# A change to a kernel

A Trainium2 kernel in raw Bass. Each change is traced through the code before it is run; then its result is given, and at the end why.

## The kernel

This version passes the check below. Parts that the changes do not touch are left out, as marked.

~~~python
from contextlib import ExitStack
import concourse.bass as bass
from concourse import mybir
F32 = mybir.dt.float32
I32 = mybir.dt.int32
ALU = mybir.AluOpType
ACT = mybir.ActivationFunctionType
AX = mybir.AxisListType
P = 128
TB = 68
GT = 4
BIG = 1e38
FAR = float(1 << 20)
def egat_kernel(nc, x, src, dst, edge_attr, W_ni, W_nj, W_fij, W_node, attn, bias, out):
    N, D = x.shape
    E = src.shape[0]
    L, H, _ = attn.shape
    HD = H * D
    C = D + 1
    HC = H * C
    K = C + 2 * D
    DST0, EF0 = C, C + D
    NB = -(-E // (P * TB))
    NB += NB % 2
    T = NB * TB
    NP = NB // 2
    NG = TB // GT
    FULL = E // T
    REST = E - FULL * T
    NQ = 125
    NCOL = N // NQ
    M = H + D
    assert NQ * NCOL == N and TB % GT == 0 and HD == P and FULL < P and E < P * T
    SLOPE = 0.2
    PAD = P * T - E
    PADR = 98
    assert PAD * D % PADR == 0 and PAD * D // PADR <= TB * HC
    nf_tab = nc.dram_tensor("nf_tab", (N, C), F32, kind="Internal").ap()
    ef_tab = nc.dram_tensor("ef_tab", (P * T, D), F32, kind="Internal").ap()
    edge_first = nc.dram_tensor("edge_first", (P * T, D), F32, kind="Internal").ap()
    u_tab = nc.dram_tensor("u_tab", (P * T, HC), F32, kind="Internal").ap()
    m_tab = nc.dram_tensor("m_tab", (P * T, H), F32, kind="Internal").ap()
    dst_tab = nc.dram_tensor("dst_tab", (P, T), F32, kind="Internal").ap()
    run_tab = nc.dram_tensor("run_tab", (N + 1, 1), F32, kind="Internal").ap()
    ef_blk = ef_tab.rearrange("(p t) d -> p (t d)", t=T)
    first_blk = edge_first.rearrange("(p t) d -> p (t d)", t=T)
    u_blk = u_tab.rearrange("(p t) c -> p (t c)", t=T)
    m_blk = m_tab.rearrange("(p t) h -> p (t h)", t=T)
    with ExitStack() as ctx:
        def sb(name, shape, dt=F32):
            return ctx.enter_context(nc.sbuf_tensor(name, shape, dt))
        def ps(name, shape):
            return ctx.enter_context(nc.psum_tensor(name, shape, F32))
        def sem(name):
            return ctx.enter_context(nc.semaphore(name))
        rows = [sb(f"rows{s}", [P, TB * K]) for s in range(2)]
        rows3 = [r[:, :].rearrange("p (t k) -> p t k", k=K) for r in rows]
        first_st = sb("first_st", [P, TB * D])
        ef_st = sb("ef_st", [P, TB * D])
        ef_new = [sb(f"ef_new{s}", [P, TB * D]) for s in range(2)]
        U = [sb(f"U{s}", [P, TB * HC]) for s in range(2)]
# ... lines 62 to 77 left out
        nf3 = nf[:, :].rearrange("q (b c) -> q b c", c=C)
        x_sb = sb("x_sb", [NQ, NCOL * D])
        w_edge = sb("w_edge", [K, HD])
        w_out = sb("w_out", [P, M])
# ... lines 82 to 85 left out
        has_edge = sb("has_edge", [NQ, NCOL])
        d1_idx = sb("d1_idx", [P, 1], I32)
        joined = sb("joined", [P, P])
        apart = sb("apart", [P, P])
        end_get = sb("end_get", [P, 1], I32)
# ... lines 91 to 95 left out
        m_in = sb("m_in", [P, H])
# ... lines 97 to 102 left out
        rden = sb("rden", [NQ, NCOL * H])
# ... lines 104 to 106 left out
        n_ps = ps("n_ps", [P, 2 * GT * P])
        z4 = U[0][0:NQ, 0:NCOL * HC].rearrange("q (b h c) -> q b h c", h=H, c=C)
        s4 = U[1][0:NQ, 0:NCOL * HD].rearrange("q (b h d) -> q b h d", h=H, d=D)
        dcol = U[0][:, 0:T + 1].bitcast(I32)
        dcolf = U[1][:, 0:T + 1]
        xmp = jw[:, 0:P].bitcast(I32)
        first_f, next_f, node_f, part_f = (rden[:, a * NCOL:(a + 1) * NCOL] for a in range(4))
        mean = m_spread[0:NQ, 0:NCOL]
        var = m_spread[0:NQ, NCOL:2 * NCOL]
        xc = ef_new[0][0:NQ, 0:NCOL * D].rearrange("q (b d) -> q b d", d=D)
        xsq = ef_new[1][0:NQ, 0:NCOL * D].rearrange("q (b d) -> q b d", d=D)
        x3 = x_sb[:, :].rearrange("q (b d) -> q b d", d=D)
        first3 = first_st[:, :].rearrange("p (t d) -> p t d", d=D)
        sc3 = [a[:, :].rearrange("p (t h) -> p t h", h=H) for a in sc]
        mx3 = [a[:, :].rearrange("p (t h) -> p t h", h=H) for a in mx]
        zeroed = sem("zeroed")
# ... lines 123 to 126 left out
        prep = sem("prep")
        lasts_t = sem("lasts_t")
        rooted = sem("rooted")
        dst_out = sem("dst_out")
        chunk_idx = sem("chunk_idx")
        chunk_in = [sem(f"chunk_in{s}") for s in range(2)]
        counted = sem("counted")
        run_out = sem("run_out")
        run_in = sem("run_in")
        run_end_in = sem("run_end_in")
        first_zero = sem("first_zero")
        nf_ready = sem("nf_ready")
        tab_out = sem("tab_out")
        w_in = sem("w_in")
# ... lines 141 to 156 left out
        ef_out = [sem(f"ef_out{s}") for s in range(2)]
# ... lines 158 to 162 left out
        u_out = [sem(f"u_out{s}") for s in range(2)]
        sliced = sem("sliced")
        normed = sem("normed")
# ... lines 166 to 171 left out
        u_in_ready = sem("u_in_ready")
        j_exp2 = sem("j_exp2")
        u_fixed = sem("u_fixed")
        z_in = sem("z_in")
        nd = sem("nd")
        s_turned = sem("s_turned")
        sT_ready = sem("sT_ready")
        n_ready = sem("n_ready")
        x_out = sem("x_out")
        passed = {e: sem(f"passed_{e}") for e in ("sp", "pool", "pe")}
        EFI = (16, 32)
        UI = (32, 16)
        DB = NQ
        AHEAD = 2
        HEAD = (NG + 1) // 2
        LEAKY_EVERY = 16
        def steps(i, span, last, turn, edges, scores):
            for jj in span:
                for stage, q in ((turn, jj + AHEAD), (edges, jj + 1), (scores, jj)):
                    for m in (2 * q, 2 * q + 1):
                        if m >= 0 and not (last and m >= 2 * NG):
                            stage(i + m // (2 * NG), m // NG % 2, m % NG)
        part_groups = [5, 4, 4, 2, NG - 15]
        part_of = [a for a, n in enumerate(part_groups) for _ in range(n)]
        groups = [range(g, min(g + GT, NCOL)) for g in range(0, NCOL, GT)]
        JS, NS = 11, 4
        WI = 16 * (4 + 2 * H)
        with nc.Block() as block:
            @block.sync
            def _(eng):
                eng.wait_ge(zeroed, 3)
                eng.dma_start(dcol[0:FULL, 1:T + 1],
                              dst[0:FULL * T].rearrange("(p t) -> p t", t=T)).then_inc(dst_in, 16)
                eng.dma_start(dcol[FULL:FULL + 1, 1:REST + 1],
                              dst[FULL * T:E].rearrange("(p t) -> p t", p=1)).then_inc(dst_in, 16)
# ... lines 207 to 209 left out
                eng.dma_start(src_sb[0:FULL, :],
                              src[0:FULL * T].rearrange("(p t) -> p t", t=T)).then_inc(src_in, 16)
                eng.dma_start(src_sb[FULL:FULL + 1, 0:REST],
                              src[FULL * T:E].rearrange("(p t) -> p t", p=1)).then_inc(src_in, 16)
                eng.dma_start(x_sb[:, :],
                              x.rearrange("(q b) d -> q (b d)", b=NCOL)).then_inc(x_in, 16)
                eng.wait_ge(prep, 1)
                eng.dma_start(dst_tab[:, :], U[1][:, 1:T + 1]).then_inc(dst_out, 16)
                eng.dma_start(ef_tab[0:FULL * T, :].rearrange("(p t) d -> p (t d)", t=T),
                              edge_attr[0:FULL * T, :].rearrange("(p t) d -> p (t d)", t=T)
                              ).then_inc(ef_out[0], 16)
                eng.dma_start(ef_tab[FULL * T:E, :], edge_attr[FULL * T:E, :]
                              ).then_inc(ef_out[1], 16)
                eng.wait_ge(prep, 12)
                eng.dma_start(run_tab[0:N, :].rearrange("(q b) o -> q (b o)", b=NCOL),
                              rden[:, 0:NCOL]).then_inc(run_out, 16)
                eng.dma_start(run_tab[N:N + 1, :], u_end[0:1, 0:1]).then_inc(run_out, 16)
                eng.wait_ge(run_out, 32)
                eng.dma_start(rden[:, NCOL:2 * NCOL],
                              run_tab[1:N + 1, :].rearrange("(q b) o -> q (b o)", b=NCOL)
                              ).then_inc(run_in, 16)
                eng.wait_ge(zeroed, 6)
                w = TB * HC
                eng.dma_start(first_blk[:, 0:w], U[0][:, :]).then_inc(u_out[0], 16)
                eng.dma_start(first_blk[:, w:2 * w], U[0][:, :]).then_inc(u_out[0], 16)
                eng.dma_start(first_blk[:, 2 * w:T * D], U[1][:, 0:T * D - 2 * w]
                              ).then_inc(u_out[1], 16)
                eng.dma_start(ef_tab[E:P * T, :].rearrange("a d -> (a d)")
                              .rearrange("(r w) -> r w", r=PADR),
                              U[1][0:PADR, 0:PAD * D // PADR]).then_inc(ef_out[1], 16)
                eng.wait_ge(u_out[0], UI[0])
                eng.wait_ge(u_out[1], UI[1])
                eng.wait_ge(ef_out[1], EFI[1])
                eng.sem_inc(first_zero, 1)
                with eng.Fori(0, L, 1) as l:
                    eng.wait_ge(w_used, l + 1)
                    eng.wait_ge(o_ready, l * (NB * NG) + 2)
                    eng.sem_inc(passed["sp"], 1)
                    lw = bass.ds(l, 1)
                    def one(ap):
                        return ap.rearrange("a b c -> (a b) c")
# ... lines 251 to 257 left out
                                      allow_slow_non_contiguous=True).then_inc(w_in, 16)
                        eng.dma_start(w_node[h * D:(h + 1) * D, :],
                                      one(W_node[lw, :, h * D:(h + 1) * D])).then_inc(w_in, 16)
                    eng.wait_ge(nf_ready, l + 1)
                    eng.dma_start(nf_tab.rearrange("(q b) c -> q (b c)", b=NCOL), nf[:, :]
                                  ).then_inc(tab_out, 16)
                    eng.wait_ge(ef_out[0], l * (16 * NP) + EFI[0])
                    eng.sem_inc(passed["sp"], 1)
                    eng.wait_ge(ef_out[1], l * (16 * NP) + EFI[1])
                    eng.wait_ge(first_out, l * (16 * NCOL) + 16 * NCOL)
                    eng.sem_inc(passed["sp"], 1)
                    def load(k, col):
                        eng.wait_ge(ef_spread, k)
                        eng.dma_start(ef_st[:, :], ef_blk[:, bass.ds(col, TB * D)]
                                      ).then_inc(ef_in, 16)
                        eng.wait_ge(dst_spread, k * D)
                        eng.dma_start(first_st[:, :], first_blk[:, bass.ds(col, TB * D)]
                                      ).then_inc(first_in, 16)
                    def store(k, b):
                        s = k[1]
                        eng.wait_ge(sums_done, k[0] * HC + (l + (HC + 1)))
                        eng.dma_start(u_blk[:, bass.ds(b * (TB * HC), TB * HC)], U[s][:, :]
                                      ).then_inc(u_out[s], 16)
                        eng.dma_start(m_blk[:, bass.ds(b * (TB * H), TB * H)], mx[s][:, H:]
                                      ).then_inc(u_out[s], 16)
                    load(l * NB + 1, 0)
                    load(l * NB + 2, TB * D)
                    with eng.Fori(0, NP - 1, 1) as i:
                        for s in range(2):
                            k = l * NB + i * 2 + s
                            load(k + 3, (i * 2 + (s + 2)) * (TB * D))
                            store((k, s), i * 2 + s)
                    for s in range(2):
                        store((l * NB + (NB - 2 + s), s), NB - 2 + s)
                eng.wait_ge(nf_ready, L + 2)
                eng.dma_start(out.rearrange("(q b) d -> q (b d)", b=NCOL), x_sb[:, :]
                              ).then_inc(x_out, 16)
                eng.wait_ge(x_out, 16)
                eng.wait_ge(ef_out[0], EFI[0] + 16 * NP * L)
                eng.wait_ge(ef_out[1], EFI[1] + 16 * NP * L)
            @block.gpsimd
            def _(eng):
# ... lines 300 to 303 left out
                eng.iota(end_get[:, :], pattern=[[0, 1]], base=0, channel_multiplier=T
                         ).then_inc(made, 1)
                eng.wait_ge(dst_out, 16)
                eng.wait_ge(chunk_idx, 1)
                for b in range(NCOL):
                    if b >= 2:
                        eng.wait_ge(counted, b - 1)
                    eng.indirect_dma_start(rows[b % 2][0:NQ, 0:T], None, dst_tab[:, :],
                                           bass.IndirectOffsetOnAxis(
                                               ap=last_idx[:, b:b + 1], axis=0)
                                           ).then_inc(chunk_in[b % 2], 16)
                eng.wait_ge(run_out, 32)
                eng.wait_ge(prep, 13)
                eng.indirect_dma_start(m_in[:, 0:1], None, run_tab[:, :],
                                       bass.IndirectOffsetOnAxis(ap=d1_idx[:, 0:1], axis=0)
                                       ).then_inc(run_end_in, 16)
                eng.wait_ge(prep, 30)
                eng.wait_ge(src_in, 32)
                eng.wait_ge(first_zero, 1)
                with eng.Fori(0, L, 1) as l:
                    eng.wait_ge(nf_ready, l + 1)
                    eng.sem_inc(passed["pool"], 1)
                    for b in range(NCOL):
                        eng.indirect_dma_start(edge_first[:, :],
                                               bass.IndirectOffsetOnAxis(
                                                   ap=first_idx[:, b:b + 1], axis=0),
                                               nf[:, b * C:b * C + D], None,
# ... lines 331 to 372 left out
                    for b in range(NCOL):
                        eng.indirect_dma_start(U[0][0:NQ, b * HC:(b + 1) * HC], None,
                                               u_tab[:, :],
                                               bass.IndirectOffsetOnAxis(
                                                   ap=last_idx[:, b:b + 1], axis=0)
                                               ).then_inc(z_in, 16)
            @block.tensor
            def _(eng):
                eng.wait_ge(prep, 3)
# ... lines 382 to 385 left out
                with eng.Fori(0, L, 1) as l:
# ... lines 387 to 403 left out
                    def edges(i, s, g):
                        n, y = (l * NB + i * 2 + s) * NG + g, (s * NG + g) % 2
                        eng.wait_ge(xT_ready, n + 3)
                        eng.wait_ge(lr_ready, n + 1)
                        eng.matmul(f_ps[y][:, :], w_edge[:, :], xT[y][0:K, :],
                                   start=True, stop=True).then_inc(f_ready, 1)
                    def scores(i, s, g):
                        n, y = (l * NB + i * 2 + s) * NG + g, (s * NG + g) % 2
                        eng.wait_ge(lr_ready, n + 3)
                        eng.wait_ge(sc_ready, n * 2 + 2)
                        for u in range(GT):
                            mm = eng.matmul(o_ps[y][:, u * M:(u + 1) * M],
                                            lr[y][:, u * P:(u + 1) * P], w_out[:, :],
                                            start=True, stop=True)
                        mm.then_inc(o_ready, 1)
# ... lines 419 to 431 left out
                    mm.then_inc(jw_turned, 1)
                    eng.wait_ge(j, l * JS + 5)
                    for h in range(H):
                        mm = eng.matmul(o_ps[0][:, h * C:(h + 1) * C],
                                        jwT[:, h * P:(h + 1) * P],
                                        U3[1][:, TB - 1, h * C:(h + 1) * C],
                                        start=True, stop=True)
                    mm.then_inc(u_in_ready, 1)
                    eng.wait_ge(nd, l * NS + 3)
                    def node_turn(n):
                        if n >= 2:
                            eng.wait_ge(sT_ready, l * len(groups) + (n - 1))
                        for u, b in enumerate(groups[n]):
                            mm = eng.transpose(xT_ps[n % 2][:, u * DB:(u + 1) * DB],
                                               U[1][0:NQ, b * HD:(b + 1) * HD],
                                               ident[0:NQ, 0:NQ])
                        mm.then_inc(s_turned, 1)
                    node_turn(0)
                    for n in range(len(groups)):
                        if n + 1 < len(groups):
                            node_turn(n + 1)
                        eng.wait_ge(sT_ready, l * len(groups) + (n + 1))
                        for u, b in enumerate(groups[n]):
                            mm = eng.matmul(n_ps[0:NQ, b * D:(b + 1) * D],
                                            xT[n % 2][:, u * DB:(u + 1) * DB], w_mean[:, :],
                                            start=True, stop=True)
                        mm.then_inc(n_ready, 1)
            @block.scalar
            def _(eng):
                eng.sem_inc(xT_ready, 2)
                eng.sem_inc(sc_ready, 4)
                eng.sem_inc(ef_spread, 1)
                eng.wait_ge(normed, 5)
                eng.activation(var, var, ACT.Sqrt).then_inc(rooted, 1)
                with eng.Fori(0, L, 1) as l:
                    def spread(k, s):
                        eng.wait_ge(ef_in, k * 16 + 16)
                        eng.wait_ge(turned, k * NG + NG)
                        eng.activation(rows3[s][:, :, EF0:K],
                                       ef_st[:, :].rearrange("p (t d) -> p t d", d=D),
                                       ACT.Copy).then_inc(ef_spread, 1)
                    def take_xT(i, s, g):
                        n, y = (l * NB + i * 2 + s) * NG + g, (s * NG + g) % 2
                        eng.wait_ge(turned, n + 2 * NG + 1)
                        eng.wait_ge(f_ready, n + 1)
                        eng.activation(xT[y][0:K, :], xT_ps[y][0:K, :], ACT.Copy
                                       ).then_inc(xT_ready, 1)
                    def weigh(k):
                        eng.wait_ge(expo_done, k * 3 + 3)
                        eng.activation(wts[:, :, :], expo[:, :, :], ACT.Exp).then_inc(wts_ready, 1)
                    def lower(i, s, g, first):
                        if s == 0 and g == 2 and not first:
                            weigh(l * NB + i * 2 - 1)
                        n, y = (l * NB + i * 2 + s) * NG + g, (s * NG + g) % 2
                        eng.wait_ge(f_ready, n + 3)
                        eng.wait_ge(lr_ready, n + 1)
                        eng.activation(f_low[y][:, :], f_ps[y][:, :], ACT.Copy, scale=SLOPE
                                       ).then_inc(f_low_ready, 1)
# ... lines 490 to 535 left out
            def _(eng):
                def wide(ap, shape):
                    return ap.broadcast_to(shape)
                eng.memset(dcol, N).then_inc(zeroed, 1)
                eng.memset(src_sb[:, :], 0).then_inc(zeroed, 1)
                eng.wait_ge(zeroed, 2)
                eng.memset(dcol[0:1, 0:1], -1).then_inc(zeroed, 1)
                eng.memset(u_end[:, :], float(E)).then_inc(zeroed, 1)
                eng.sem_inc(lr_ready, 2)
                eng.sem_inc(prod_done, 4)
                eng.sem_inc(dst_spread, D)
                eng.wait_ge(dst_in, 48)
                eng.tensor_copy(dcolf, dcol).then_inc(prep, 1)
                eng.wait_ge(made, 3)
                eng.tensor_scalar(ident[:, :], xmp, 0.0, None, ALU.is_equal).then_inc(prep, 1)
                eng.wait_ge(prep, 1)
                eng.tensor_copy(jwT[:, 0:P], wide(dcolf[:, T:T + 1], [P, P])).then_inc(prep, 1)
                eng.tensor_tensor(same[:, :], dcolf[:, 1:T + 1], dcolf[:, 0:T], ALU.is_equal
                                  ).then_inc(prep, 1)
# ... lines 555 to 569 left out
                eng.tensor_copy(last_idx[:, :], part_f).then_inc(chunk_idx, 1)
                eng.tensor_scalar(jwT[:, P:2 * P], xmp, 0.0, None, ALU.is_lt).then_inc(prep, 1)
                eng.wait_ge(prep, 9)
                eng.scalar_tensor_tensor(joined[:, :], f_ps[0][:, 0:P], dcolf[:, 1:2],
                                         jwT[:, P:2 * P], ALU.is_equal, ALU.mult
                                         ).then_inc(prep, 1)
                eng.wait_ge(prep, 10)
                eng.tensor_scalar(apart[:, :], joined[:, :], -1.0, BIG, ALU.add, ALU.mult
                                  ).then_inc(prep, 1)
                for b in range(NCOL):
                    eng.wait_ge(chunk_in[b % 2], 16 * (b // 2 + 1))
                    eng.tensor_scalar(U[0][0:NQ, (b % 2) * T:(b % 2 + 1) * T],
                                      rows[b % 2][0:NQ, 0:T], node_f[:, b:b + 1], None,
                                      ALU.is_lt, ALU.add, accum_out=first_f[:, b:b + 1]
                                      ).then_inc(counted, 1)
                eng.wait_ge(counted, NCOL)
                eng.scalar_tensor_tensor(first_f, part_f, float(T), first_f, ALU.mult, ALU.add
                                         ).then_inc(prep, 1)
                eng.tensor_scalar(d1_idx[:, :], dcolf[:, 1:2], 1.0, float(N), ALU.add, ALU.min
                                  ).then_inc(prep, 1)
                eng.wait_ge(dst_out, 16)
                eng.tensor_copy(m_in[:, 1:2], end_get[:, :]).then_inc(prep, 1)
                eng.tensor_scalar(m_in[:, 2:3], dcolf[:, 1:2], float(N - 1), None, ALU.min
                                  ).then_inc(prep, 1)
                eng.wait_ge(prep, 15)
                eng.memset(U[0][:, :], 0.0).then_inc(zeroed, 1)
                eng.memset(U[1][:, :], 0.0).then_inc(zeroed, 1)
                eng.wait_ge(x_in, 16)
                wide_q = [NQ, NCOL, D]
                eng.tensor_reduce(mean, x3, AX.X, ALU.add).then_inc(normed, 1)
                eng.wait_ge(normed, 1)
                eng.tensor_scalar(mean, mean, 1.0 / D, None, ALU.mult).then_inc(normed, 1)
                eng.wait_ge(normed, 2)
                mean_w = wide(mean.rearrange("q (b o) -> q b o", o=1), wide_q)
                var_w = wide(var.rearrange("q (b o) -> q b o", o=1), wide_q)
                eng.tensor_tensor(xc, x3, mean_w, ALU.subtract).then_inc(normed, 1)
                eng.wait_ge(normed, 3)
                eng.tensor_tensor(xsq, xc, xc, ALU.mult).then_inc(normed, 1)
                eng.wait_ge(normed, 4)
                eng.tensor_reduce(var, xsq, AX.X, ALU.add).then_inc(prep, 1)
                eng.wait_ge(prep, 16)
                eng.tensor_scalar(var, var, 1.0 / D, 1e-5, ALU.mult, ALU.add).then_inc(normed, 1)
                eng.wait_ge(rooted, 1)
                eng.reciprocal(var, var).then_inc(normed, 1)
                eng.wait_ge(normed, 6)
                eng.tensor_tensor(xc, xc, var_w, ALU.mult).then_inc(normed, 1)
                eng.wait_ge(normed, 7)
                eng.memset(nf3[:, :, D:C], 1.0)
                eng.tensor_scalar(nf3[:, :, 0:D], xc, 0.0, None, ALU.max).then_inc(nf_ready, 1)
                eng.memset(w_out[:, :], 0.0).then_inc(prep, 1)
                eng.wait_ge(prep, 17)
                eng.tensor_reduce(w_out[:, H:M], ident[:, :].rearrange("p (h d) -> p d h", d=D),
                                  AX.X, ALU.add).then_inc(prep, 1)
                eng.wait_ge(prep, 18)
                eng.tensor_scalar(w_out[:, H:M], w_out[:, H:M], 1.0 / H, None, ALU.mult
                                  ).then_inc(w_used, 1)
                eng.wait_ge(run_in, 16)
                eng.wait_ge(run_end_in, 16)
                eng.tensor_tensor(has_edge[:, :], first_f, next_f, ALU.is_lt).then_inc(prep, 1)
                eng.wait_ge(prep, 19)
                eng.scalar_tensor_tensor(last_idx[:, :], next_f, -1.0, has_edge[:, :],
                                         ALU.add, ALU.mult).then_inc(prep, 1)
                eng.tensor_scalar(part_f, has_edge[:, :], -FAR, FAR, ALU.mult, ALU.add
                                  ).then_inc(prep, 1)
                eng.wait_ge(prep, 21)
                eng.tensor_tensor(first_idx[:, :], part_f, first_f, ALU.add).then_inc(prep, 1)
                col, here = m_end[:, 0:1], m_end[:, 1:2]
                eng.scalar_tensor_tensor(col, m_in[:, 0:1], -1.0, m_in[:, 1:2],
                                         ALU.add, ALU.subtract).then_inc(prep, 1)
                eng.wait_ge(prep, 23)
                eng.tensor_scalar(here, col, 0.0, None, ALU.is_ge).then_inc(prep, 1)
                eng.wait_ge(prep, 24)
                eng.scalar_tensor_tensor(here, col, float(T), here, ALU.is_lt, ALU.mult
                                         ).then_inc(prep, 1)
                eng.wait_ge(prep, 25)
                eng.tensor_tensor(m_end[:, 2:3], col, here, ALU.mult).then_inc(prep, 1)
                eng.tensor_scalar(m_end[:, 3:4], here, -FAR, FAR, ALU.mult, ALU.add
                                  ).then_inc(prep, 1)
                eng.wait_ge(prep, 27)
                eng.tensor_tensor(end_get[:, :], m_in[:, 1:2], m_end[:, 2:3], ALU.add
                                  ).then_inc(prep, 1)
                eng.scalar_tensor_tensor(end_put[:, :], m_in[:, 0:1], -1.0, m_end[:, 3:4],
                                         ALU.add, ALU.add).then_inc(prep, 1)
                eng.tensor_copy(d1_idx[:, :], m_in[:, 2:3]).then_inc(prep, 1)
                eng.wait_ge(prep, 30)
                with eng.Fori(0, L, 1) as l:
                    eng.wait_ge(w_in, l * WI + WI)
                    eng.tensor_scalar(w_mean[:, :], w_node[:, :], 1.0 / H, None, ALU.mult
# ... lines 658 to 660 left out
                    def slice_b(k, col, s):
                        eng.tensor_copy(same_b[s][:, :], same[:, bass.ds(col, TB)]
                                        ).then_inc(sliced, 1)
                        eng.tensor_copy(cut_b[s][:, :], cut[:, bass.ds(col, TB)]
                                        ).then_inc(sliced, 1)
                    def spread_dst(k, s, first):
                        eng.wait_ge(first_in, k * 16 + 16)
                        eng.wait_ge(turned, k * NG + NG)
                        eng.wait_ge(sliced, k * 2 + 2)
                        eng.wait_ge(dst_spread, k * D + D)
                        for d in range(D):
                            before = (nf_d1[:, d:d + 1] if first
                                      else rows3[1 - s][:, TB - 1, DST0 + d:DST0 + d + 1])
                            eng.tensor_tensor_scan(rows3[s][:, :, DST0 + d], same_b[s][:, :],
                                                   first3[:, :, d], before,
                                                   ALU.mult, ALU.add).then_inc(dst_spread, 1)
                    def leaky2(n):
                        for y in range(2):
                            eng.wait_ge(f_low_ready, n + (y + 1))
                            eng.wait_ge(o_ready, n + (y + 1))
                            eng.tensor_tensor(lr[y][:, :], f_ps[y][:, :], f_low[y][:, :], ALU.max
                                              ).then_inc(lr_ready, 1)
# ... lines 683 to 781 left out
                    eng.tensor_tensor(u_in3, o_ps[0][:, 0:HC].rearrange("p (h c) -> p h c", h=H),
                                      w_j[0], ALU.mult).then_inc(j, 1)
                    eng.tensor_tensor(u_end3, u_end3, w_j[1], ALU.mult).then_inc(j, 1)
                    eng.wait_ge(j, l * JS + 10)
                    eng.tensor_tensor(u_end[:, :], u_end[:, :], u_in[:, :], ALU.add
                                      ).then_inc(j, 1)
                    eng.wait_ge(z_in, l * (16 * NCOL) + 16 * NCOL)
                    rden3 = rden[:, :].rearrange("q (b h) -> q b h", h=H)
                    eng.reciprocal(rden3, z4[:, :, :, D]).then_inc(nd, 1)
                    eng.wait_ge(nd, l * NS + 1)
                    eng.tensor_tensor(rden3, rden3,
                                      wide(has_edge[:, :].rearrange("q (b o) -> q b o", o=1),
                                           [NQ, NCOL, H]), ALU.mult).then_inc(nd, 1)
                    eng.wait_ge(nd, l * NS + 2)
                    eng.tensor_tensor(s4, z4[:, :, :, 0:D],
                                      wide(rden[:, :].rearrange("q (b h o) -> q b h o", h=H, o=1),
                                           [NQ, NCOL, H, D]), ALU.mult).then_inc(nd, 1)
                    eng.wait_ge(n_ready, l * len(groups) + len(groups))
                    bank = 2 * GT * P // 2 // D
                    for a, z in ((0, bank), (bank, NCOL)):
                        cp = eng.tensor_copy(nf3[:, a:z, 0:D],
                                             n_ps[0:NQ, a * D:z * D]
                                             .rearrange("q (b d) -> q b d", d=D))
                        if a == 0:
                            cp.then_inc(nd, 1)
                    cp.then_inc(nf_ready, 1)
                eng.wait_ge(nf_ready, L + 1)
                eng.tensor_tensor(x3, x3, nf3[:, :, 0:D], ALU.add).then_inc(nf_ready, 1)
_INS = ['x', 'src', 'dst', 'edge_attr_32', 'L0_gnn_W_ni', 'L0_gnn_W_nj', 'L0_gnn_W_fij',
        'L0_gnn_W_node', 'L0_gnn_attn', 'L0_gnn_bias']
def kernel(**inputs):
# ... lines 813 to 818 left out
    for name in _INS:
        a = _np.ascontiguousarray(inputs[name])
        arrays[f"in_{name}_dram"] = a
        args.append(nc.dram_tensor(f"in_{name}_dram", a.shape, _mybir.dt.from_np(a.dtype),
                                   kind="ExternalInput").ap())
    args.append(nc.dram_tensor("out_0_dram", inputs['x'].shape, _mybir.dt.float32,
# ... lines 825 to 829 left out
~~~

## The check

Each version is built for the chip and then run in the instruction-level simulator with its race detector on. The run must end, and the outputs must be finite and agree with the reference within bounds. A version can fail by a data race, a semaphore race, a deadlock, NaN or inf, wrong values, a read of memory that it has not written, or a refusal by the build. The simulator fills memory that was never written with NaN and refuses most reads of bytes that still belong to an earlier tile.

## Change 1, to the kernel above

~~~diff
--- before.py
+++ after.py
@@ -34,7 +34,7 @@
     SLOPE = 0.2
     PAD = P * T - E
     PADR = 98
-    assert PAD * D % PADR == 0 and PAD * D // PADR <= TB * HC
+    assert PAD * D % PADR == 0 and PAD * D // PADR <= TB * D
     nf_tab = nc.dram_tensor("nf_tab", (N, C), F32, kind="Internal").ap()
     ef_tab = nc.dram_tensor("ef_tab", (P * T, D), F32, kind="Internal").ap()
     edge_first = nc.dram_tensor("edge_first", (P * T, D), F32, kind="Internal").ap()
@@ -116,6 +116,11 @@
         xc = ef_new[0][0:NQ, 0:NCOL * D].rearrange("q (b d) -> q b d", d=D)
         xsq = ef_new[1][0:NQ, 0:NCOL * D].rearrange("q (b d) -> q b d", d=D)
         x3 = x_sb[:, :].rearrange("q (b d) -> q b d", d=D)
+        per = TB * K // T
+        slots = ([rows[a][0:NQ, c * T:(c + 1) * T] for a in range(2) for c in range(per)]
+                 + [U[1][0:NQ, T + 1 + c * T:T + 1 + (c + 1) * T]
+                    for c in range((TB * HC - T - 1) // T)])
+        assert len(slots) >= NCOL and NCOL % 5 == 0
         first3 = first_st[:, :].rearrange("p (t d) -> p t d", d=D)
         sc3 = [a[:, :].rearrange("p (t h) -> p t h", h=H) for a in sc]
         mx3 = [a[:, :].rearrange("p (t h) -> p t h", h=H) for a in mx]
@@ -129,12 +134,11 @@
         rooted = sem("rooted")
         dst_out = sem("dst_out")
         chunk_idx = sem("chunk_idx")
-        chunk_in = [sem(f"chunk_in{s}") for s in range(2)]
+        chunk_in = [sem(f"chunk_in{w}") for w in range(5)]
         counted = sem("counted")
         run_out = sem("run_out")
         run_in = sem("run_in")
         run_end_in = sem("run_end_in")
-        first_zero = sem("first_zero")
         nf_ready = sem("nf_ready")
         tab_out = sem("tab_out")
         w_in = sem("w_in")
@@ -172,15 +176,15 @@
         u_in_ready = sem("u_in_ready")
         j_exp2 = sem("j_exp2")
         u_fixed = sem("u_fixed")
-        z_in = sem("z_in")
+        z_in = [sem(f"z_in{a}") for a in range(3)]
         nd = sem("nd")
         s_turned = sem("s_turned")
         sT_ready = sem("sT_ready")
         n_ready = sem("n_ready")
         x_out = sem("x_out")
         passed = {e: sem(f"passed_{e}") for e in ("sp", "pool", "pe")}
-        EFI = (16, 32)
-        UI = (32, 16)
+        EFI = (48, 16)
+        UI = (16 * NP, 16 * NP)
         DB = NQ
         AHEAD = 2
         HEAD = (NG + 1) // 2
@@ -194,7 +198,14 @@
         part_groups = [5, 4, 4, 2, NG - 15]
         part_of = [a for a, n in enumerate(part_groups) for _ in range(n)]
         groups = [range(g, min(g + GT, NCOL)) for g in range(0, NCOL, GT)]
-        JS, NS = 11, 4
+        parts = [range(0, 2), range(2, 4), range(4, len(groups))]
+        part_cols = [range(groups[p[0]][0], groups[p[-1]][-1] + 1) for p in parts]
+        col_part = [a for a, cols in enumerate(part_cols) for _ in cols]
+        NPART = len(parts)
+        assert part_cols[2][0] * D == GT * P
+        JS, NS = 11, 3 * NPART
+        WAVES = 5
+        WCOLS = NCOL // WAVES
         WI = 16 * (4 + 2 * H)
         with nc.Block() as block:
             @block.sync
@@ -215,11 +226,6 @@
                               x.rearrange("(q b) d -> q (b d)", b=NCOL)).then_inc(x_in, 16)
                 eng.wait_ge(prep, 1)
                 eng.dma_start(dst_tab[:, :], U[1][:, 1:T + 1]).then_inc(dst_out, 16)
-                eng.dma_start(ef_tab[0:FULL * T, :].rearrange("(p t) d -> p (t d)", t=T),
-                              edge_attr[0:FULL * T, :].rearrange("(p t) d -> p (t d)", t=T)
-                              ).then_inc(ef_out[0], 16)
-                eng.dma_start(ef_tab[FULL * T:E, :], edge_attr[FULL * T:E, :]
-                              ).then_inc(ef_out[1], 16)
                 eng.wait_ge(prep, 12)
                 eng.dma_start(run_tab[0:N, :].rearrange("(q b) o -> q (b o)", b=NCOL),
                               rden[:, 0:NCOL]).then_inc(run_out, 16)
@@ -228,19 +234,6 @@
                 eng.dma_start(rden[:, NCOL:2 * NCOL],
                               run_tab[1:N + 1, :].rearrange("(q b) o -> q (b o)", b=NCOL)
                               ).then_inc(run_in, 16)
-                eng.wait_ge(zeroed, 6)
-                w = TB * HC
-                eng.dma_start(first_blk[:, 0:w], U[0][:, :]).then_inc(u_out[0], 16)
-                eng.dma_start(first_blk[:, w:2 * w], U[0][:, :]).then_inc(u_out[0], 16)
-                eng.dma_start(first_blk[:, 2 * w:T * D], U[1][:, 0:T * D - 2 * w]
-                              ).then_inc(u_out[1], 16)
-                eng.dma_start(ef_tab[E:P * T, :].rearrange("a d -> (a d)")
-                              .rearrange("(r w) -> r w", r=PADR),
-                              U[1][0:PADR, 0:PAD * D // PADR]).then_inc(ef_out[1], 16)
-                eng.wait_ge(u_out[0], UI[0])
-                eng.wait_ge(u_out[1], UI[1])
-                eng.wait_ge(ef_out[1], EFI[1])
-                eng.sem_inc(first_zero, 1)
                 with eng.Fori(0, L, 1) as l:
                     eng.wait_ge(w_used, l + 1)
                     eng.wait_ge(o_ready, l * (NB * NG) + 2)
@@ -258,12 +251,11 @@
                                       allow_slow_non_contiguous=True).then_inc(w_in, 16)
                         eng.dma_start(w_node[h * D:(h + 1) * D, :],
                                       one(W_node[lw, :, h * D:(h + 1) * D])).then_inc(w_in, 16)
-                    eng.wait_ge(nf_ready, l + 1)
+                    eng.wait_ge(nf_ready, l * NPART + NPART)
                     eng.dma_start(nf_tab.rearrange("(q b) c -> q (b c)", b=NCOL), nf[:, :]
                                   ).then_inc(tab_out, 16)
                     eng.wait_ge(ef_out[0], l * (16 * NP) + EFI[0])
                     eng.sem_inc(passed["sp"], 1)
-                    eng.wait_ge(ef_out[1], l * (16 * NP) + EFI[1])
                     eng.wait_ge(first_out, l * (16 * NCOL) + 16 * NCOL)
                     eng.sem_inc(passed["sp"], 1)
                     def load(k, col):
@@ -281,6 +273,8 @@
                         eng.dma_start(m_blk[:, bass.ds(b * (TB * H), TB * H)], mx[s][:, H:]
                                       ).then_inc(u_out[s], 16)
                     load(l * NB + 1, 0)
+                    eng.wait_ge(ef_out[1], l * (16 * NP) + EFI[1])
+                    eng.sem_inc(passed["sp"], 1)
                     load(l * NB + 2, TB * D)
                     with eng.Fori(0, NP - 1, 1) as i:
                         for s in range(2):
@@ -289,7 +283,7 @@
                             store((k, s), i * 2 + s)
                     for s in range(2):
                         store((l * NB + (NB - 2 + s), s), NB - 2 + s)
-                eng.wait_ge(nf_ready, L + 2)
+                eng.wait_ge(nf_ready, (L + 1) * NPART + 1)
                 eng.dma_start(out.rearrange("(q b) d -> q (b d)", b=NCOL), x_sb[:, :]
                               ).then_inc(x_out, 16)
                 eng.wait_ge(x_out, 16)
@@ -306,24 +300,24 @@
                 eng.wait_ge(dst_out, 16)
                 eng.wait_ge(chunk_idx, 1)
                 for b in range(NCOL):
-                    if b >= 2:
-                        eng.wait_ge(counted, b - 1)
-                    eng.indirect_dma_start(rows[b % 2][0:NQ, 0:T], None, dst_tab[:, :],
+                    eng.indirect_dma_start(slots[b], None, dst_tab[:, :],
                                            bass.IndirectOffsetOnAxis(
                                                ap=last_idx[:, b:b + 1], axis=0)
-                                           ).then_inc(chunk_in[b % 2], 16)
+                                           ).then_inc(chunk_in[b // WCOLS], 16)
                 eng.wait_ge(run_out, 32)
                 eng.wait_ge(prep, 13)
                 eng.indirect_dma_start(m_in[:, 0:1], None, run_tab[:, :],
                                        bass.IndirectOffsetOnAxis(ap=d1_idx[:, 0:1], axis=0)
                                        ).then_inc(run_end_in, 16)
-                eng.wait_ge(prep, 30)
+                eng.wait_ge(prep, 27)
                 eng.wait_ge(src_in, 32)
-                eng.wait_ge(first_zero, 1)
+                eng.wait_ge(u_out[0], UI[0])
+                eng.wait_ge(u_out[1], UI[1])
                 with eng.Fori(0, L, 1) as l:
-                    eng.wait_ge(nf_ready, l + 1)
-                    eng.sem_inc(passed["pool"], 1)
                     for b in range(NCOL):
+                        if b == part_cols[col_part[b]][0]:
+                            eng.wait_ge(nf_ready, l * NPART + (col_part[b] + 1))
+                            eng.sem_inc(passed["pool"], 1)
                         eng.indirect_dma_start(edge_first[:, :],
                                                bass.IndirectOffsetOnAxis(
                                                    ap=first_idx[:, b:b + 1], axis=0),
@@ -375,7 +369,7 @@
                                                u_tab[:, :],
                                                bass.IndirectOffsetOnAxis(
                                                    ap=last_idx[:, b:b + 1], axis=0)
-                                               ).then_inc(z_in, 16)
+                                               ).then_inc(z_in[col_part[b]], 16)
             @block.tensor
             def _(eng):
                 eng.wait_ge(prep, 3)
@@ -437,8 +431,10 @@
                                         U3[1][:, TB - 1, h * C:(h + 1) * C],
                                         start=True, stop=True)
                     mm.then_inc(u_in_ready, 1)
-                    eng.wait_ge(nd, l * NS + 3)
                     def node_turn(n):
+                        for a, p in enumerate(parts):
+                            if n == p[0]:
+                                eng.wait_ge(nd, l * NS + 3 * (a + 1))
                         if n >= 2:
                             eng.wait_ge(sT_ready, l * len(groups) + (n - 1))
                         for u, b in enumerate(groups[n]):
@@ -446,9 +442,10 @@
                                                U[1][0:NQ, b * HD:(b + 1) * HD],
                                                ident[0:NQ, 0:NQ])
                         mm.then_inc(s_turned, 1)
-                    node_turn(0)
                     for n in range(len(groups)):
-                        if n + 1 < len(groups):
+                        if any(n == p[0] for p in parts):
+                            node_turn(n)
+                        if not any(n == p[-1] for p in parts):
                             node_turn(n + 1)
                         eng.wait_ge(sT_ready, l * len(groups) + (n + 1))
                         for u, b in enumerate(groups[n]):
@@ -461,7 +458,21 @@
                 eng.sem_inc(xT_ready, 2)
                 eng.sem_inc(sc_ready, 4)
                 eng.sem_inc(ef_spread, 1)
-                eng.wait_ge(normed, 5)
+                eng.wait_ge(zeroed, 5)
+                eng.wait_ge(dst_out, 16)
+                for b in range(NB):
+                    eng.dma_start(first_blk[:, b * TB * D:(b + 1) * TB * D], first_st[:, :]
+                                  ).then_inc(u_out[b % 2], 16)
+                eng.dma_start(ef_tab[E:P * T, :].rearrange("a d -> (a d)")
+                              .rearrange("(r w) -> r w", r=PADR),
+                              first_st[0:PADR, 0:PAD * D // PADR]).then_inc(ef_out[0], 16)
+                eng.dma_start(ef_tab[FULL * T:E, :], edge_attr[FULL * T:E, :]
+                              ).then_inc(ef_out[0], 16)
+                attr_blk = edge_attr[0:FULL * T, :].rearrange("(p t) d -> p (t d)", t=T)
+                for a, z in ((0, TB * D), (TB * D, T * D)):
+                    eng.dma_start(ef_blk[0:FULL, a:z], attr_blk[:, a:z]
+                                  ).then_inc(ef_out[1 if a else 0], 16)
+                eng.wait_ge(normed, 6)
                 eng.activation(var, var, ACT.Sqrt).then_inc(rooted, 1)
                 with eng.Fori(0, L, 1) as l:
                     def spread(k, s):
@@ -541,6 +552,7 @@
                 eng.wait_ge(zeroed, 2)
                 eng.memset(dcol[0:1, 0:1], -1).then_inc(zeroed, 1)
                 eng.memset(u_end[:, :], float(E)).then_inc(zeroed, 1)
+                eng.memset(first_st[:, :], 0.0).then_inc(zeroed, 1)
                 eng.sem_inc(lr_ready, 2)
                 eng.sem_inc(prod_done, 4)
                 eng.sem_inc(dst_spread, D)
@@ -576,24 +588,6 @@
                 eng.wait_ge(prep, 10)
                 eng.tensor_scalar(apart[:, :], joined[:, :], -1.0, BIG, ALU.add, ALU.mult
                                   ).then_inc(prep, 1)
-                for b in range(NCOL):
-                    eng.wait_ge(chunk_in[b % 2], 16 * (b // 2 + 1))
-                    eng.tensor_scalar(U[0][0:NQ, (b % 2) * T:(b % 2 + 1) * T],
-                                      rows[b % 2][0:NQ, 0:T], node_f[:, b:b + 1], None,
-                                      ALU.is_lt, ALU.add, accum_out=first_f[:, b:b + 1]
-                                      ).then_inc(counted, 1)
-                eng.wait_ge(counted, NCOL)
-                eng.scalar_tensor_tensor(first_f, part_f, float(T), first_f, ALU.mult, ALU.add
-                                         ).then_inc(prep, 1)
-                eng.tensor_scalar(d1_idx[:, :], dcolf[:, 1:2], 1.0, float(N), ALU.add, ALU.min
-                                  ).then_inc(prep, 1)
-                eng.wait_ge(dst_out, 16)
-                eng.tensor_copy(m_in[:, 1:2], end_get[:, :]).then_inc(prep, 1)
-                eng.tensor_scalar(m_in[:, 2:3], dcolf[:, 1:2], float(N - 1), None, ALU.min
-                                  ).then_inc(prep, 1)
-                eng.wait_ge(prep, 15)
-                eng.memset(U[0][:, :], 0.0).then_inc(zeroed, 1)
-                eng.memset(U[1][:, :], 0.0).then_inc(zeroed, 1)
                 eng.wait_ge(x_in, 16)
                 wide_q = [NQ, NCOL, D]
                 eng.tensor_reduce(mean, x3, AX.X, ALU.add).then_inc(normed, 1)
@@ -606,52 +600,70 @@
                 eng.wait_ge(normed, 3)
                 eng.tensor_tensor(xsq, xc, xc, ALU.mult).then_inc(normed, 1)
                 eng.wait_ge(normed, 4)
-                eng.tensor_reduce(var, xsq, AX.X, ALU.add).then_inc(prep, 1)
-                eng.wait_ge(prep, 16)
+                eng.tensor_reduce(var, xsq, AX.X, ALU.add).then_inc(normed, 1)
+                eng.wait_ge(normed, 5)
                 eng.tensor_scalar(var, var, 1.0 / D, 1e-5, ALU.mult, ALU.add).then_inc(normed, 1)
                 eng.wait_ge(rooted, 1)
                 eng.reciprocal(var, var).then_inc(normed, 1)
-                eng.wait_ge(normed, 6)
+                eng.wait_ge(normed, 7)
                 eng.tensor_tensor(xc, xc, var_w, ALU.mult).then_inc(normed, 1)
-                eng.wait_ge(normed, 7)
+                eng.wait_ge(normed, 8)
                 eng.memset(nf3[:, :, D:C], 1.0)
-                eng.tensor_scalar(nf3[:, :, 0:D], xc, 0.0, None, ALU.max).then_inc(nf_ready, 1)
-                eng.memset(w_out[:, :], 0.0).then_inc(prep, 1)
-                eng.wait_ge(prep, 17)
+                eng.tensor_scalar(nf3[:, :, 0:D], xc, 0.0, None, ALU.max).then_inc(nf_ready, NPART)
+                eng.memset(w_out[:, :], 0.0).then_inc(normed, 1)
+                eng.wait_ge(normed, 9)
                 eng.tensor_reduce(w_out[:, H:M], ident[:, :].rearrange("p (h d) -> p d h", d=D),
-                                  AX.X, ALU.add).then_inc(prep, 1)
-                eng.wait_ge(prep, 18)
+                                  AX.X, ALU.add).then_inc(normed, 1)
+                eng.wait_ge(normed, 10)
                 eng.tensor_scalar(w_out[:, H:M], w_out[:, H:M], 1.0 / H, None, ALU.mult
                                   ).then_inc(w_used, 1)
+                for b in range(NCOL):
+                    if b % WCOLS == 0:
+                        eng.wait_ge(chunk_in[b // WCOLS], 16 * WCOLS)
+                    o = b % (TB * HC // T)
+                    if b > o:
+                        eng.wait_ge(counted, b - TB * HC // T + 1)
+                    eng.tensor_scalar(U[0][0:NQ, o * T:(o + 1) * T],
+                                      slots[b], node_f[:, b:b + 1], None,
+                                      ALU.is_lt, ALU.add, accum_out=first_f[:, b:b + 1]
+                                      ).then_inc(counted, 1)
+                eng.wait_ge(counted, NCOL)
+                eng.scalar_tensor_tensor(first_f, part_f, float(T), first_f, ALU.mult, ALU.add
+                                         ).then_inc(prep, 1)
+                eng.tensor_scalar(d1_idx[:, :], dcolf[:, 1:2], 1.0, float(N), ALU.add, ALU.min
+                                  ).then_inc(prep, 1)
+                eng.tensor_copy(m_in[:, 1:2], end_get[:, :]).then_inc(prep, 1)
+                eng.tensor_scalar(m_in[:, 2:3], dcolf[:, 1:2], float(N - 1), None, ALU.min
+                                  ).then_inc(prep, 1)
                 eng.wait_ge(run_in, 16)
                 eng.wait_ge(run_end_in, 16)
                 eng.tensor_tensor(has_edge[:, :], first_f, next_f, ALU.is_lt).then_inc(prep, 1)
-                eng.wait_ge(prep, 19)
+                eng.wait_ge(prep, 16)
                 eng.scalar_tensor_tensor(last_idx[:, :], next_f, -1.0, has_edge[:, :],
                                          ALU.add, ALU.mult).then_inc(prep, 1)
                 eng.tensor_scalar(part_f, has_edge[:, :], -FAR, FAR, ALU.mult, ALU.add
                                   ).then_inc(prep, 1)
-                eng.wait_ge(prep, 21)
+                eng.wait_ge(prep, 18)
                 eng.tensor_tensor(first_idx[:, :], part_f, first_f, ALU.add).then_inc(prep, 1)
                 col, here = m_end[:, 0:1], m_end[:, 1:2]
                 eng.scalar_tensor_tensor(col, m_in[:, 0:1], -1.0, m_in[:, 1:2],
                                          ALU.add, ALU.subtract).then_inc(prep, 1)
-                eng.wait_ge(prep, 23)
+                eng.wait_ge(prep, 20)
                 eng.tensor_scalar(here, col, 0.0, None, ALU.is_ge).then_inc(prep, 1)
-                eng.wait_ge(prep, 24)
+                eng.wait_ge(prep, 21)
                 eng.scalar_tensor_tensor(here, col, float(T), here, ALU.is_lt, ALU.mult
                                          ).then_inc(prep, 1)
-                eng.wait_ge(prep, 25)
+                eng.wait_ge(prep, 22)
                 eng.tensor_tensor(m_end[:, 2:3], col, here, ALU.mult).then_inc(prep, 1)
                 eng.tensor_scalar(m_end[:, 3:4], here, -FAR, FAR, ALU.mult, ALU.add
                                   ).then_inc(prep, 1)
-                eng.wait_ge(prep, 27)
+                eng.wait_ge(prep, 24)
                 eng.tensor_tensor(end_get[:, :], m_in[:, 1:2], m_end[:, 2:3], ALU.add
                                   ).then_inc(prep, 1)
                 eng.scalar_tensor_tensor(end_put[:, :], m_in[:, 0:1], -1.0, m_end[:, 3:4],
                                          ALU.add, ALU.add).then_inc(prep, 1)
                 eng.tensor_copy(d1_idx[:, :], m_in[:, 2:3]).then_inc(prep, 1)
-                eng.wait_ge(prep, 30)
+                eng.wait_ge(prep, 27)
                 with eng.Fori(0, L, 1) as l:
                     eng.wait_ge(w_in, l * WI + WI)
                     eng.tensor_scalar(w_mean[:, :], w_node[:, :], 1.0 / H, None, ALU.mult
@@ -785,27 +797,26 @@
                     eng.wait_ge(j, l * JS + 10)
                     eng.tensor_tensor(u_end[:, :], u_end[:, :], u_in[:, :], ALU.add
                                       ).then_inc(j, 1)
-                    eng.wait_ge(z_in, l * (16 * NCOL) + 16 * NCOL)
                     rden3 = rden[:, :].rearrange("q (b h) -> q b h", h=H)
-                    eng.reciprocal(rden3, z4[:, :, :, D]).then_inc(nd, 1)
-                    eng.wait_ge(nd, l * NS + 1)
-                    eng.tensor_tensor(rden3, rden3,
-                                      wide(has_edge[:, :].rearrange("q (b o) -> q b o", o=1),
-                                           [NQ, NCOL, H]), ALU.mult).then_inc(nd, 1)
-                    eng.wait_ge(nd, l * NS + 2)
-                    eng.tensor_tensor(s4, z4[:, :, :, 0:D],
-                                      wide(rden[:, :].rearrange("q (b h o) -> q b h o", h=H, o=1),
-                                           [NQ, NCOL, H, D]), ALU.mult).then_inc(nd, 1)
-                    eng.wait_ge(n_ready, l * len(groups) + len(groups))
-                    bank = 2 * GT * P // 2 // D
-                    for a, z in ((0, bank), (bank, NCOL)):
-                        cp = eng.tensor_copy(nf3[:, a:z, 0:D],
-                                             n_ps[0:NQ, a * D:z * D]
-                                             .rearrange("q (b d) -> q b d", d=D))
-                        if a == 0:
-                            cp.then_inc(nd, 1)
-                    cp.then_inc(nf_ready, 1)
-                eng.wait_ge(nf_ready, L + 1)
+                    for a, cols in enumerate(part_cols):
+                        c, n = slice(cols[0], cols[-1] + 1), len(cols)
+                        eng.wait_ge(z_in[a], l * (16 * n) + 16 * n)
+                        eng.reciprocal(rden3[:, c, :], z4[:, c, :, D]).then_inc(nd, 1)
+                        eng.wait_ge(nd, l * NS + (3 * a + 1))
+                        eng.tensor_tensor(rden3[:, c, :], rden3[:, c, :],
+                                          wide(has_edge[:, c].rearrange("q (b o) -> q b o", o=1),
+                                               [NQ, n, H]), ALU.mult).then_inc(nd, 1)
+                        eng.wait_ge(nd, l * NS + (3 * a + 2))
+                        eng.tensor_tensor(s4[:, c, :, :], z4[:, c, :, 0:D],
+                                          wide(rden3[:, c, :]
+                                               .rearrange("q b (h o) -> q b h o", o=1),
+                                               [NQ, n, H, D]), ALU.mult).then_inc(nd, 1)
+                        eng.wait_ge(n_ready, l * len(groups) + (parts[a][-1] + 1))
+                        eng.tensor_copy(nf3[:, c, 0:D],
+                                        n_ps[0:NQ, c.start * D:c.stop * D]
+                                        .rearrange("q (b d) -> q b d", d=D)
+                                        ).then_inc(nf_ready, 1)
+                eng.wait_ge(nf_ready, (L + 1) * NPART)
                 eng.tensor_tensor(x3, x3, nf3[:, :, 0:D], ALU.add).then_inc(nf_ready, 1)
 _INS = ['x', 'src', 'dst', 'edge_attr_32', 'L0_gnn_W_ni', 'L0_gnn_W_nj', 'L0_gnn_W_fij',
         'L0_gnn_W_node', 'L0_gnn_attn', 'L0_gnn_bias']
~~~

### Trace

1. Hunks in order:
 - Pad assert: bound becomes `TB * D`.
 - `slots`: chunk tiles in `rows[0]`, `rows[1]` and the tail of `U[1]`.
 - Semaphores: five `chunk_in`, three `z_in`, no `first_zero`; `EFI`, `UI` renumbered.
 - `parts`, `part_cols`, `NS = 9`, `WAVES`.
 - SP: initial `ef_tab` copies and zero stores removed; `nf_ready` scaled; the `ef_out[1]` wait moves behind the first `load`.
 - Pool: chunk gathers unthrottled, `prep` 27, `u_out` waits, scatter per part, `z_in` per part.
 - PE: `node_turn` per part.
 - ACT: zero, pad and attribute DMAs; `normed` 6.
 - DVE: `first_st` memset, norm before counting, `U` memsets dropped, `prep` renumbered, tail per part.

2. Shapes. `part_cols[2][0] * D == GT * P` gives 16·D = 512, so D = 32, H = 4, C = 33, HC = 132, K = 97. The old zero stores need 17952 < T·32 ≤ 26928, so T is 680 or 816. N and E are not printed; NCOL is a multiple of 5, above 16 and at most 32, from `n_ps`. NCOL = 20 serves as the example. With T = 680, `per` = 6596//680 = 9, giving 18 slots, plus (8976−681)//680 = 12, so 30. With T = 816: 16 + 9 = 25. The pad assert depends on E and cannot be evaluated; nothing printed contradicts it.

3. Do the chunk gathers collide with live data? `U[1]` slots start at T+1; `dcolf` is `U[1][:, 0:T + 1]` and the `dst_tab` store reads 1:T+1, so they are disjoint. Pool waits `dst_out` 16 and `chunk_idx` 1 first. Each `chunk_in[w]` gets WCOLS DMAs, 4·16 = 64, and DVE waits `16 * WCOLS`, the whole count, so partial completions cannot satisfy it. DVE output slot o = b % 13: at b = 13 the wait is `counted` ≥ 1, op 0 done; at b = 19 it is 7, op 6 done. Slot 12 ends at 8840 of 8976. Closed.

4. Do later writers of `rows` and `U` wait for the counting? Pool's loop follows `prep` 27, after `counted` ≥ NCOL. SP enters its loop only after `prep` 12, which follows it too; its block loads also need `first_out`, thus Pool scatters. ACT's `spread` needs `ef_in`. DVE itself is in sequence. Closed. `last_idx` is rewritten after every chunk wave was awaited.

5. `prep` by hand: `apart` 11; `first_f` 12, `d1_idx` 13, `m_in` 14 and 15; `has_edge` 16, `last_idx` 17, `part_f` 18, `first_idx` 19, `col` 20, `here` 21 and 22, `m_end` 23 and 24, `end_get` 25, `end_put` 26, `d1_idx` 27. Waits 16, 18, 20, 21, 22, 24, 27 match. Pool's 13 still means `d1_idx`. `normed`: mean 1, 2; xc 3; xsq 4; var 5, 6; reciprocal 7; xc 8; `w_out` 9, 10. ACT waits 6 before the root; DVE waits 7, 8, 9, 10 at the right places.

6. DVE's `dst_out` wait vanished with the `U[1]` memset. Does anything still need it? `dcolf` remains intact and is read for `m_in[:, 2:3]`. Later `U[1]` writes follow `chunk_in`, whose gathers Pool issued after `dst_out`. `end_get`'s iota is covered by DVE's earlier `eng.wait_ge(made, 3)`. Closed.

7. Does anything need zeros in `U`? Lines of the scan are left out. The zero stores were the visible use. At every layer's end `U[0]` holds z and `U[1]` holds s, so if L exceeds 1 zero seeds could not have been relied on. No printed line reads an unset `U` byte; this remains a small unseen risk.

8. New ACT DMAs. `zeroed` increments: dcol, src_sb, dcol[0], u_end, first_st = 5, so the wait for 5 covers the memset. NB zero stores alternate, NP per `u_out`, equal to `UI = (16 * NP, 16 * NP)`. `ef_out[0]` gets pad, tail row and block 0: 48; `ef_out[1]` gets 16. The four `ef_tab` regions are disjoint. Is `first_st` overwritten while still being read? Pool awaits both full `u_out` counts before scattering, SP awaits `first_out` and `ef_out[0]` 48 (the pad read) before `load`. `edge_first` zeros land before the scatter by the same chain. These are plain copies, which the Trainium skill's DMA page lets the ACT queue issue.

9. Late `ef_out[1]` wait. Block 0 columns come from the first attribute DMA, the tail row and the pad, all in `ef_out[0]`. In later layers block 0 is an even store. Block 1 is loaded after `l * (16 * NP) + EFI[1]`. No store of the current layer can raise `ef_out[1]` before that load. The extra `passed["sp"]` increments match no wait in the print.

10. `nf_ready`: 3 at first, 3 per layer, then the final add: DVE waits (L+1)·3, SP (L+1)·3+1. Pool at layer 0 waits 1, 2, 3; at layer 1 it waits 4, 5, 6, each after its part's copy. Scatter part 0 reads only columns 0..7, while DVE later writes 8..15. The previous layer's loads of `edge_first` are finished by then. SP's `nf_tab` store waits for all three. Is `.then_inc(nf_ready, NPART)` legal? The Trainium skill's summary lists compute semaphores as stepping by 1; `sem_inc(lr_ready, 2)` uses a larger step, but as a separate instruction. Whether the builder refuses 3 on a tensor instruction is not shown, so some doubt stays.

11. Node tail. Per layer `nd` rises 1..9; DVE waits 1, 2, 4, 5, 7, 8; PE waits 3, 6, 9 at groups 0, 2, 4. PE order: turn 0, turn 1, matmul 0, matmul 1; turn 2 after `nd` 6, turn 3, matmuls 2, 3; turn 4 after `nd` 9, matmul 4. Each group is turned once. DVE's part 0 copy waits `n_ready` 2, available without `nd` 6, so there is no cycle; parts 1 and 2 wait 4 and 5. `node_turn(2)` needs `sT_ready` 1, from group 0's evacuation.

12. Do PE and DVE meet in an `n_ps` bank? Parts 0 and 1 share bank 0 (16·32 = 512 floats). While DVE copies columns 0:256, PE's matmul 2 waits for `nd` 6, posted by a DVE multiply issued after that copy; the Trainium skill's PSUM page calls the VectorE queue strict FIFO, and the multiply also follows two `nd` waits. Part 2 lies in bank 1 and waits `nd` 9. No copy crosses a bank. The transposes of part 0 read `U[1]` columns that part 1 does not write.

13. `z_in[a]` gets 16·n per layer, with n = 8, 8 and 4, and DVE waits exactly that. `rden3[:, c, :]` slices are disjoint, with a matching broadcast shape.

14. Ranking: no certain fault. The remaining doubts are the step of 3, the pad bound and unprinted lines. The riskiest new access is PE writing bank 0 for part 1 after DVE's part 0 read; `eng.wait_ge(nd, l * NS + 3 * (a + 1))` closes it. The forecast is a pass.

Verdict before the run: it passes the check (chance of passing: 80 in 100).

### Result

The version passed the check.

## Why change 1 passed

A near version failed with a data race:

~~~text
RaceCondition: Single-core race (core 0)
WRITE(U0) without proper synchronization with prior op WRITE(U0) which is DVE instruction #31, but this WRITE is only synchronized with DVE instructions through #29.
Prior Instruction I-3900 : DVE TensorScalarPtr wait:S[chunk_in0]>=80 out=[dt.float32@U0_set:[[8976, 125], [1, 816]], dt.float32@rden_set:[[100, 125], [1, 1]]] in=[dt.float32@rows0_set:[[6596, 125], [1, 816]], dt.float32@rden_set+50:[[100, 125], [1, 1]]] op0=AluOpType.is_lt reverse0=False op1=AluOpType.add reverse1=False apply_transpose=False is_tensor_scalar_addr=False is_scalar_tensor_tensor=False is_tensor_tensor_scan=False negate_second_output=False  update:S[counted]++1
[cut]
~~~

From that version to this one:

~~~diff
--- before.py
+++ after.py
@@ -275,4 +275,5 @@
                     load(l * NB + 1, 0)
                     eng.wait_ge(ef_out[1], l * (16 * NP) + EFI[1])
+                    eng.sem_inc(passed["sp"], 1)
                     load(l * NB + 2, TB * D)
                     with eng.Fori(0, NP - 1, 1) as i:
@@ -620,5 +621,8 @@
                     if b % WCOLS == 0:
                         eng.wait_ge(chunk_in[b // WCOLS], 16 * WCOLS)
-                    eng.tensor_scalar(U[0][0:NQ, (b % 2) * T:(b % 2 + 1) * T],
+                    o = b % (TB * HC // T)
+                    if b > o:
+                        eng.wait_ge(counted, b - TB * HC // T + 1)
+                    eng.tensor_scalar(U[0][0:NQ, o * T:(o + 1) * T],
                                       slots[b], node_f[:, b:b + 1], None,
                                       ALU.is_lt, ALU.add, accum_out=first_f[:, b:b + 1]
~~~

The easiest place to break is the DVE counting loop. In the old kernel, Pool waited `counted, b - 1` before gather b, so the `chunk_in` wait before operation b also showed that operation b-2 had finished. The change removes that throttle, and DVE's `chunk_in` waits, now five waves, no longer order its own writes. Each `U[0]` output slot therefore needs its own order.

The message prints T = 816, NCOL = 25 (`rden` is 100 wide with H = 4) and WCOLS = 5 (80 = 16·5). `TB * HC // T` is 8976 // 816 = 11 slots. The wait `eng.wait_ge(counted, b - TB * HC // T + 1)` asks for 1 at b = 11, 12 at b = 22 and 14 at b = 24. Each value covers the last writer of that slot.

The near version kept `(b % 2) * T` with no `counted` wait. Its message names the b = 0 operation (`chunk_in0` >= 80, input `rows0`, scalar `rden_set+50`) as the prior write. The later write is likely b = 2, to the same 816 columns. The message supplies the rule: a second write to the same `U0` bytes must be synchronized with the first, and same-engine order did not count.

No printed line reads these comparison outputs before they are overwritten; the sums go to `first_f`. Harm on a chip is not shown (not run).

The trace in hindsight. The forecast was right. Step 3 decided it, with the right line but the wrong sizes.
- Step 3: "4·16 = 64" is 5·16 = 80. "b % 13" is b % 11, so the first reuse is b = 11. "Slot 12 ends at 8840" should be slot 10 ending at 8976, the full width.
- Step 10: "at layer 1 it waits 4, 5, 6" is right. Step 11: "parts 1 and 2 wait 4 and 5" should be 4 and 7, because 25 columns make seven groups; turns and matmuls 5 and 6 are missing.
- Step 13: "8, 8 and 4" is 8, 8 and 9.

These came from the assumed NCOL = 20 and T = 680. Step 4's "DVE itself is in sequence" is not enough by the message's rule; `eng.wait_ge(counted, NCOL)` is what orders the later DVE writes. Step 12 leaned on strict FIFO and on two `nd` waits. The pass settles, for build and simulator, the increment of 3, the pad bound and the `U` zeros. Step 9's `passed["sp"]` rested on left-out lines.

To carry over. When a gather's throttle on a consumer counter is removed, check whether it also ordered the consumer's own scratch writes. Then give each reused slot a completion wait on its last writer, even on the same engine.
